# A change to a kernel

A Trainium2 kernel in raw Bass. Each change is traced through the code before it is run; then its result is given, and at the end why.

## The inputs

From the reference program:

~~~python
kernel_name = 'mk_perceiver_d1_seqx_r4_1b18ce'
~~~

The reference program's inputs, by name, type and shape:

~~~text
x: float32 [16, 64, 256]
ctx_1024: float32 [16, 1601, 256]
L0_xattn_Wq: float32 [256, 256]
L0_xattn_bq: float32 [256]
L0_xattn_Wk: float32 [256, 256]
L0_xattn_bk: float32 [256]
L0_xattn_Wv: float32 [256, 256]
L0_xattn_bv: float32 [256]
L0_xattn_Wo: float32 [256, 256]
L0_xattn_bo: float32 [256]
L0_attn_W_in: float32 [1160, 256]
L0_attn_W_conv: float32 [512, 1, 4]
L0_attn_b_conv: float32 [512]
L0_attn_A_log: float32 [8, 64, 64]
L0_attn_D: float32 [8, 64]
L0_attn_dt_bias: float32 [8]
L0_attn_norm_w: float32 [512]
L0_attn_W_out: float32 [256, 512]
L0_ffn_Ws1: float32 [256, 1024]
L0_ffn_bs1: float32 [1024]
L0_ffn_Ws2: float32 [512, 256]
L0_ffn_bs2: float32 [256]
L0_ffn_We1: float32 [12, 256, 1536]
L0_ffn_be1: float32 [12, 1536]
L0_ffn_We2: float32 [12, 768, 256]
L0_ffn_be2: float32 [12, 256]
L0_ffn_Wr: float32 [256, 12]
L0_ffn_br: float32 [12]
~~~

## The kernel

This version passes the check below. Parts that the changes do not touch are left out, as marked.

~~~python
from contextlib import ExitStack
import numpy as np
import concourse.bass as bass
from concourse import mybir
F32 = mybir.dt.float32
F32R = mybir.dt.float32r
BF16 = mybir.dt.bfloat16
U32 = mybir.dt.uint32
ALU = mybir.AluOpType
ACT = mybir.ActivationFunctionType
AX_X = mybir.AxisListType.X
P = 128
NB, L, D = 16, 64, 256
# ... lines 14 to 33 left out
DI, NS, NH, HD = 512, 64, 8, 64
# ... lines 35 to 39 left out
BP = NB // 2
SPT = BP // 2
TB = 16
CH = L // TB
TX, XRING = 4, 2
E, HR, HS = 12, 768, 512
# ... lines 46 to 50 left out
        self.eng, self.sem, self.n = eng, sem, 0
# ... lines 52 to 64 left out
def load_weights(sp, d, sb, a, m, ssm_loaded, slots_cleared):
# ... lines 66 to 72 left out
    sp.dma_start(a["bv"][:, :], d["bv"].partition_broadcast(P)).then_inc(a["loaded"], 16)
    sp.dma_start(a["bo"][:, :], d["bo"].partition_broadcast(P)).then_inc(a["loaded"], 16)
# ... lines 75 to 78 left out
    sp.dma_start(d["x_slots"].rearrange("(t p) d -> p t d", p=P),
                 sb["zeros"][:, :].unsqueeze(1).broadcast_to([P, RTILES, D])).then_inc(slots_cleared, 16)
def load_inputs(nc, d, sb):
    with ExitStack() as ctx:
        loaded = ctx.enter_context(nc.semaphore("l_loaded"))
        made = ctx.enter_context(nc.semaphore("l_made"))
        chain = ctx.enter_context(nc.semaphore("l_chain"))
# ... lines 86 to 113 left out
def layer_norm(nc, sb, tag, xln=None, loads=None, grouped=False):
    with ExitStack() as ctx:
# ... lines 116 to 122 left out
        chain = ctx.enter_context(nc.semaphore(f"{tag}_chain"))
        var_ready = ctx.enter_context(nc.semaphore(f"{tag}_var_ready"))
        rstd_ready = ctx.enter_context(nc.semaphore(f"{tag}_rstd_ready"))
        xln_ready = ctx.enter_context(nc.semaphore(f"{tag}_xln_ready"))
        turned = ctx.enter_context(nc.semaphore(f"{tag}_turned"))
        copied = ctx.enter_context(nc.semaphore(f"{tag}_copied"))
# ... lines 129 to 134 left out
        def _(dve):
# ... lines 136 to 142 left out
            nc.vector.tensor_scalar(vare[:, :], mv[:, :, 1], LN_EPS, None, ALU.add).then_inc(var_ready, 1)
            dve.wait_ge(rstd_ready, 1)
            for t in range(TT):
                nc.vector.tensor_scalar(xln[:, t, :], sb["x"][:, t, :], mv[:, t, 0:1], rstd[:, t:t + 1],
                                        ALU.subtract, ALU.mult).then_inc(xln_ready, 1)
# ... lines 148 to 173 left out
def load_ssm(sp, d, m, loaded):
# ... lines 175 to 184 left out
    for b in range(2):
        for e in range(2):
            sp.dma_start(m["a_raw"][NS * b:NS * (b + 1), e, :], d["a_log"][NS * e:NS * (e + 1), :]).then_inc(loaded, 16)
SSM_LOADS = 15
A_LOADS = 6
def query_projection(nc, sb, a):
    with ExitStack() as ctx:
# ... lines 192 to 194 left out
        scaled = ctx.enter_context(nc.semaphore("q_scaled"))
        done = ctx.enter_context(nc.semaphore("q_done"))
# ... lines 197 to 217 left out
def attention(nc, d, sb, a):
    with ExitStack() as ctx:
        def sbuf(name, shape, dt=F32):
            return ctx.enter_context(nc.sbuf_tensor(name, shape, dt))
        def sem(name):
            return ctx.enter_context(nc.semaphore(name))
# ... lines 224 to 235 left out
        ps_s = [ctx.enter_context(nc.psum_tensor(f"ps_s{i}", [P, 2, 512], F32)) for i in range(2)]
        ps_v = ctx.enter_context(nc.psum_tensor("ps_v", [P, 512], F32))
        ps_k = [ctx.enter_context(nc.psum_tensor(f"ps_k{i}", [P, 512], F32)) for i in range(2)]
        ps_o = ctx.enter_context(nc.psum_tensor("ps_o", [P, 512], F32))
# ... lines 240 to 258 left out
        def pairs(eng, batch, tail=None):
            for par in range(2):
                batch(par, par)
            with eng.Fori(1, NB // 2 - 1) as it:
                for par in range(2):
                    batch(it * 2 + par, par)
            for par in range(2):
                batch(NB - 2 + par, par)
            if tail:
                tail()
# ... lines 269 to 275 left out
        def kept(q):
            c, j, pair = q // 4, q // 2 % 2, q % 2
            return HG * KD * j + HG * c + HQ * pair
        @block.sync
        def _(sp):
# ... lines 281 to 286 left out
            pairs(sp, batch)
        @block.gpsimd
        def _(pool):
            def spread_part(n, par, j):
                pool.tensor_tensor(
                    qbd[par][:, j, :, :],
                    a["qT"][:, j, bass.ds(n * L, L)].unsqueeze(1).broadcast_to([P, HG, L]),
                    sb["gmask"][:, :].unsqueeze(2).broadcast_to([P, HG, L]), ALU.mult).then_inc(qbd_ready, 1)
            def scale_values(g, par, t):
# ... lines 296 to 300 left out
                pool.tensor_tensor(vn[0:rows, slot, :].rearrange("p (h e) -> p h e", h=H),
                                   vb[0:rows, slot, :].rearrange("p (h e) -> p h e", h=H),
                                   rz[0:rows, i, :].unsqueeze(2).broadcast_to([rows, H, DH]), ALU.mult)\
                    .then_inc(vn_ready, 1)
            def batch(n, par):
# ... lines 306 to 308 left out
                for t in range(NT):
# ... lines 310 to 316 left out
                    pool.tensor_tensor(half[0:rows, :, :], prob[0:rows, slot, :, 0:L // 2],
                                       prob[0:rows, slot, :, L // 2:L], ALU.add).then_inc(half_ready, 1)
# ... lines 319 to 321 left out
                    pool.tensor_tensor(quarter[0:rows, i, :, :], half[0:rows, :, 0:L // 4],
                                       half[0:rows, :, L // 4:L // 2], ALU.add).then_inc(quarter_ready, 1)
# ... lines 324 to 328 left out
            pairs(pool, batch, tail)
        @block.scalar
        def _(act):
# ... lines 332 to 336 left out
            def batch(n, par):
# ... lines 338 to 340 left out
                for t in range(NT):
# ... lines 342 to 346 left out
                    nc.scalar.activation(prob[0:rows, slot, :, :], prob[0:rows, slot, :, :], ACT.Exp)\
                        .then_inc(exp_ready, 1)
            act.wait_ge(a["loaded"], 16 * A_LOADS)
            pairs(act, batch)
        @block.tensor
        def _(pe):
# ... lines 353 to 362 left out
            def values_product(g, n, par, t, back):
# ... lines 364 to 368 left out
                for q in range(H // HQ):
                    j, c = q % (HC // HQ), q // (HC // HQ)
                    ins = nc.tensor.matmul(ps_o[HQ * DH * j:HQ * DH * (j + 1), c * HQ * L:(c + 1) * HQ * L],
                                           vn[0:rows, slot, HQ * DH * q:HQ * DH * (q + 1)],
                                           prob[0:rows, slot, kept(q):kept(q) + HQ, :].rearrange("p h l -> p (h l)"),
# ... lines 374 to 376 left out
            def batch(n, par):
# ... lines 378 to 380 left out
                for t in range(NT):
# ... lines 382 to 395 left out
                    for c in range(KD):
                        for j in range(P // GR):
                            group = slice(GR * j, GR * (j + 1))
                            ins = nc.tensor.matmul(ps_s[i][0:rows, j, c * HG * L:(c + 1) * HG * L],
# ... lines 400 to 411 left out
            pairs(pe, batch, tail)
        @block.vector
        def _(dve):
            def sum_tile(g, par, t):
# ... lines 416 to 419 left out
                nc.vector.tensor_reduce(z[0:rows, i, :], quarter[0:rows, i, :, :], AX_X, ALU.add)\
# ... lines 421 to 428 left out
            def take_output(n):
                o = ps_o[:, 0:KD * HQ * L].rearrange("p (c i l) -> p (c i) l", c=KD, i=HQ)
# ... lines 431 to 433 left out
                nc.vector.tensor_tensor(
                    otmp[:, :, :, :].rearrange("p c i l -> p (c i) l"), o,
                    sb["qmask"][:, :].unsqueeze(2).broadcast_to([P, KD * HQ, L]), ALU.mult).then_inc(o_masked, 1)
            def fold_output(n):
                dve.wait_ge(o_masked, n + 1)
                nc.vector.tensor_reduce(a["oT"][:, :, bass.ds(n * L, L)],
                                        otmp[:, :, :, :].rearrange("p c i l -> p c l i"), AX_X, ALU.add)\
                    .then_inc(o_read, 1)
            def batch(n, par):
                for t in range(NT):
# ... lines 444 to 452 left out
                    nc.vector.tensor_tensor(vb[0:rows, slot, :], ps_v[0:rows, 0:D], a["bv"][0:rows, :], ALU.add)\
# ... lines 454 to 462 left out
                    nc.vector.tensor_tensor(prob[0:rows, slot, :, :], scores,
                                            mx[0:rows, slot, :].unsqueeze(2).broadcast_to([rows, H, L]),
                                            ALU.subtract).then_inc(sub_ready, 1)
# ... lines 466 to 477 left out
            pairs(dve, batch, tail)
def output_projection(nc, sb, a):
    with ExitStack() as ctx:
        ps = ctx.enter_context(nc.psum_tensor("op_ps", [P, TT, 512], F32))
        biased = ctx.enter_context(nc.semaphore("op_biased"))
        done = ctx.enter_context(nc.semaphore("op_done"))
# ... lines 484 to 492 left out
        def _(dve):
            for t in range(TT):
                nc.vector.tensor_tensor(sb["x"][:, t, :], sb["x"][:, t, :], a["bo"][:, :], ALU.add).then_inc(biased, 1)
            for t in range(TT):
                dve.wait_ge(done, t + 1)
                dve.wait_ge(biased, t + 1)
                nc.vector.tensor_tensor(sb["x"][:, t, :], sb["x"][:, t, :], ps[:, t, 0:D], ALU.add)
def tokens_of(g):
    return slice(P * g, P * (g + 1))
def by_batch(v, Q):
    return v.rearrange("p (c q b l) -> p q b c l", c=CH, q=2, l=TB)[:, Q, :, :, :]
def load_rows(sp, m, s, i, x_loaded):
    k, ch, t = i % XRING, i * TX // TB, i * TX % TB
    for r in range(4):
        for b in range(2):
            row = 32 * r + NTERM * b
            for part, first, rep in ((0, 0, 3), (1, 3, 2), (2, 5, 1)):
                sp.dma_start(m["x_rows"][row + first:row + first + rep, k, :, :],
                             s["x"][part, ch, :, 2 * r + b, t:t + TX, :].rearrange("q l c -> q (l c)")
                             .partition_broadcast(rep)).then_inc(x_loaded[k], 16)
ROW_LOADS = 24
def load_b_rows(sp, m, s, b_loaded):
    for r in range(4):
        for b in range(2):
            row = 32 * r + NTERM * b
            for first, parts in ((0, 3), (3, 2), (5, 1)):
                for q in range(2):
                    sp.dma_start(m["b_rows"][row + first:row + first + parts, q, :, NS * b:NS * (b + 1)]
                                 .rearrange("k (c l) n -> k c l n", c=CH),
                                 s["b"][0:parts, :, q, 2 * r + b, :, :]).then_inc(b_loaded, 16)
B_LOADS = 48
def ssm_projections(nc, d, sb, m, f, s, loaded, dt_spread, b_loaded, x_loaded):
    with ExitStack() as ctx:
        def sbuf(name, shape, dt=F32):
            return ctx.enter_context(nc.sbuf_tensor(name, shape, dt))
        def sem(name):
            return ctx.enter_context(nc.semaphore(name))
        XPS = 4
        conv = sbuf("conv", [P, 2, NB, L])
        dt_v = sbuf("dt_v", [P, BP, NH])
        dt_a = sbuf("dt_a", [P, BP, NH])
        xp = sbuf("xp", [P, XPS, PARTS, DI], BF16)
        b3 = sbuf("b3", [P, PARTS, BP, NS], BF16)
        ps = [ctx.enter_context(nc.psum_tensor(f"sp_ps{i}", [P, 2, 512], F32)) for i in range(4)]
        product = sem("sp_product")
        dt_taken = sem("sp_dt_taken")
        dt_act = sem("sp_dt_act")
        dt_ready = sem("sp_dt_ready")
# ... lines 541 to 548 stand in the diff
        x_ready = sem("sp_x_ready")
        b_high, b_left, b_middle, b_low = sem("sp_b_high"), sem("sp_b_left"), sem("sp_b_middle"), sem("sp_b_low")
        x_high, x_left, x_middle, x_low = sem("sp_x_high"), sem("sp_x_left"), sem("sp_x_middle"), sem("sp_x_low")
        b_stored = sem("sp_b_stored")
        x_stored = [sem(f"sp_x_stored{i}") for i in range(XPS)]
        blank = sem("sp_blank")
        cz_first = sem("sp_cz_first")
        cleared, made, left_bias = sem("sp_cleared"), sem("sp_made"), sem("sp_left_bias")
# ... lines 557 to 559 left out
        jobs = [("dt", 0)] + [("x", c) for c in range(XC)] + [("b", 0), ("c", 0), ("z", 0)] \
            + [("turn", i) for i in range(BP // 2)] + [("z", i) for i in range(1, BP // 2)]
        def job(kind, c=0):
            return jobs.index((kind, c))
        def out_of(eng, j):
            kind, c = jobs[j]
            if kind == "dt":
                eng.wait_ge(dt_taken, 1)
# ... lines 568 to 577 left out
        def banks(kind, c=0):
            return ps[job(kind, c) % 4][:, :, :].rearrange("p a s -> p (a s)")
# ... lines 580 to 582 left out
        def _(pool):
            pool.memset(m["b_rows"][:, :, :, :].rearrange("p q l n -> p (q l n)").bitcast(F32), 0.0).then_inc(blank, 1)
            pool.memset(m["cz"][:, :, :], 0.0).then_inc(blank, 1)
            clear_biases(pool, f, cleared)
            build_routing(pool, f, made)
            bias_parts(pool, sb, f, left_bias)
        @block.sync
        def _(sp):
            load_experts(sp, d, f, cleared)
# ... lines 592 to 604 stand in the diff
            sp.wait_ge(blank, 1)
            sp.wait_ge(b_stored, 16 * PARTS)
            load_b_rows(sp, m, s, b_loaded)
            for g in range(BP):
                sp.wait_ge(x_low, g + 1)
                sp.dma_start(s["x"][:, g // 2, g % 2, :, :, :].rearrange("k b l c -> (b l) k c"), xp[:, g % XPS, :, :])\
                  .then_inc(x_stored[g % XPS], 16)
                if g == 3:
# ... lines 613 to 616 left out
            for i in range(XPS):
                sp.wait_ge(x_stored[i], 16 * BP // XPS)
        @block.tensor
        def _(pe):
            pe.wait_ge(loaded, SSM_LOADS * 16)
            for j, (kind, c) in enumerate(jobs):
                if j >= 4:
                    out_of(pe, j - 4)
                if kind == "x" or kind == "c":
                    w = m["wzx"][:, :, DI + c * P:DI + (c + 1) * P] if kind == "x" else m["wc"][:, :, :]
# ... lines 627 to 630 left out
                elif kind == "dt" or kind == "b":
                    w, n = (m["wdt"], NH) if kind == "dt" else (m["wb"], NS)
                    for q in range(BP):
# ... lines 634 to 637 left out
                elif kind == "z":
                    for i in range(2):
                        for k in range(KD):
                            ins = nc.tensor.matmul(ps[j % 4][:, i, :], sb["xlnT"][:, k, tokens_of(2 * c + i)],
                                                   m["wzx"][:, k, 0:DI], start=(k == 0), stop=(k == KD - 1))
# ... lines 643 to 651 left out
        def _(act):
            def conv_first(c):
# ... lines 654 to 656 left out
                nc.scalar.activation(conv[:, c % 2, :, :].rearrange("p b l -> p (b l)"), banks("x", c), ACT.Identity,
                                     bias=m["convb"][:, c:c + 1], scale=m["convw"][:, c, 3:4]).then_inc(conv_bias, 1)
            def silu_x(c):
                act.wait_ge(conv_done, c + 1)
                for Q in range(2):
                    nc.scalar.activation(by_batch(m["xs"][:, c, :], Q),
                                         conv[:, c % 2, 8 * Q:8 * Q + 8, :].rearrange("p b (c l) -> p b c l", c=CH),
# ... lines 664 to 667 left out
                    nc.scalar.activation(m["zs"][:, 2 * c + i, :], half("z", c, i), ACT.Silu).then_inc(z_ready, 1)
            def high(q):
                act.wait_ge(product, job("turn", q // 2) + 1)
                if q >= XPS:
                    act.wait_ge(x_stored[q % XPS], 16 * (q // XPS))
                nc.scalar.copy(xp[:, q % XPS, 0, :], half("turn", q // 2, q % 2)).then_inc(x_high, 1)
            def middle(q):
                act.wait_ge(x_left, q + 1)
# ... lines 676 to 682 stand in the diff
            dc.link(nc.scalar.activation(dt_a[:, :, :], dt_a[:, :, :], ACT.Exp, scale=-1.0))
            dc.link(nc.scalar.activation(dt_a[:, :, :], dt_a[:, :, :], ACT.Ln, bias=1.0))
            conv_first(0)
            conv_first(1)
            for c in range(XC):
                silu_x(c)
                if c + 2 < XC:
                    conv_first(c + 2)
                if c == 1:
                    act.wait_ge(product, job("b") + 1)
                    b = banks("b")[:, 0:BP * NS].rearrange("p (q n) -> p q n", q=BP)
                    nc.scalar.copy(b3[:, 0, :, :], b).then_inc(b_high, 1)
                if c == 2:
                    act.wait_ge(b_left, 1)
                    b = banks("b")[:, 0:BP * NS].rearrange("p (q n) -> p q n", q=BP)
                    nc.scalar.copy(b3[:, 1, :, :], b).then_inc(b_middle, 1)
                    act.wait_ge(product, job("c") + 1)
                    for e in range(2):
                        rows = slice(NS * e, NS * (e + 1))
                        v = banks("c")[rows, :].rearrange("p (q e l) -> p q e l", e=2, l=L)
# ... lines 703 to 706 left out
            for e in range(2):
                place_c(nc, m, e, slice(0, BP), 0).then_inc(cz_first, 1)
            high(0)
            high(1)
            for q in range(BP):
                middle(q)
                if q + 2 < BP:
                    high(q + 2)
            for c in range(1, BP // 2):
                gates(c)
        @block.vector
        def _(dve):
            cc = Chain(dve, conv_chain)
            def convolve(c):
                dve.wait_ge(conv_bias, c + 1)
                x4 = banks("x", c).rearrange("p (b l) -> p b l", b=NB)
                for k in range(1, 4):
                    out = conv[:, c % 2, :, k:L]
                    ins = nc.vector.scalar_tensor_tensor(out=out, in0=x4[:, :, 0:L - k],
                                                         scalar=m["convw"][:, c, 3 - k:4 - k], in1=out,
                                                         op0=ALU.mult, op1=ALU.add)
                    if k < 3:
                        cc.link(ins)
                ins.then_inc(conv_done, 1)
            def leave(q):
                v = half("turn", q // 2, q % 2)
                dve.wait_ge(x_high, q + 1)
                nc.vector.tensor_tensor(v, v, xp[:, q % XPS, 0, :], ALU.subtract).then_inc(x_left, 1)
            def low(q):
# ... lines 736 to 752 stand in the diff
                if c == 2:
                    dve.wait_ge(b_high, 1)
                    nc.vector.tensor_tensor(b, b, b3[:, 0, :, :], ALU.subtract).then_inc(b_left, 1)
                if c == 3:
                    dve.wait_ge(b_middle, 1)
                    nc.vector.tensor_tensor(b3[:, 2, :, :], b, b3[:, 1, :, :], ALU.subtract).then_inc(b_low, 1)
            leave(0)
            leave(1)
            for q in range(BP):
                low(q)
                if q + 2 < BP:
                    leave(q + 2)
def place_c(nc, m, e, pairs, ch):
    rows = slice(NS * e, NS * (e + 1))
    return nc.scalar.copy(m["cz"][rows, pairs, TB * e:TB * e + 33 * (TB - 1) + 1:33],
                          m["CT"][rows, pairs, TB * ch:TB * (ch + 1)])
def state_space(nc, sb, m, s, dt_spread, b_loaded, x_loaded):
    with ExitStack() as ctx:
        def sbuf(name, shape, dt=F32):
# ... lines 772 to 788 stand in the diff
        y_full = sem("m_y_full")
        y_taken = sem("m_y_taken")
        squared = sem("m_squared")
        summed = sem("m_summed")
        c_placed = sem("m_c_placed")
        block = ctx.enter_context(nc.Block())
        def at(k):
            return k // SPT, k % SPT
        def pairs(k):
            return slice(2 * (k % SPT), 2 * (k % SPT) + 2)
        def flat(v):
            return v.rearrange("p a c -> p (a c)")
        def last_of(ch, Q):
            return SPT * (TB * (ch + 1) - 1) + 2 * Q + 1
        @block.sync
        def _(sp):
# ... lines 805 to 825 stand in the diff
                    place_c(nc, m, e, slice(4 * Q, 4 * Q + 4), ch).then_inc(c_placed, 1)
            def squares(g):
                act.wait_ge(y_taken, g + 1)
# ... lines 829 to 848 stand in the diff
        def _(pe):
            def inputs(k):
# ... lines 851 to 863 stand in the diff
            def outputs(k):
                t, q = at(k)
                ch, tt, Q = t // TB, t % TB, q // 2
                pe.wait_ge(state_ready, k + 1)
                if tt == 0 and ch and q % 2 == 0:
                    pe.wait_ge(c_placed, 4 * (ch - 1) + 2 * Q + 2)
                    pe.wait_ge(y_taken, 2 * (ch - 1) + Q + 1)
                for i in range(2):
                    pair = 2 * q + i
                    j = pair % 4
                    ins = nc.tensor.matmul(ps_y[Q][32 * j:32 * j + 32, :], m["cz"][:, pair, 32 * tt:32 * tt + 32],
                                           state[:, pair, :], start=(tt == 0), stop=False, skip_group_check=True)
                ins.then_inc(y_added, 1)
                if tt == TB - 1 and q % 2 == 1:
                    for c in range(XC):
                        ins = nc.tensor.matmul(ps_y[Q][:, c * P:(c + 1) * P], m["xs"][:, c, tokens_of(2 * ch + Q)],
                                               m["skip"][:, c, :], start=False, stop=True, skip_group_check=True)
                    ins.then_inc(y_full, 1)
            pe.wait_ge(b_loaded, 16 * B_LOADS)
            for k in range(STEPS + YLAG):
                if k < STEPS:
                    inputs(k)
                if k >= YLAG:
                    outputs(k - YLAG)
        @block.vector
        def _(dve):
            def take_output(g):
                dve.wait_ge(y_full, g + 1)
                nc.vector.tensor_tensor(m["zs"][:, g, :], ps_y[g % 2][:, :], m["zs"][:, g, :], ALU.mult)\
                    .then_inc(y_taken, 1)
            def sum_squares(g):
                dve.wait_ge(squared, g + 1)
# ... lines 896 to 913 stand in the diff
                    sum_squares(2 * (t // TB - 1) + q // 2)
            for Q in range(2):
                take_output(2 * (CH - 1) + Q)
            for Q in range(2):
                sum_squares(2 * (CH - 1) + Q)
def ssm_output(nc, sb, m):
    with ExitStack() as ctx:
        G = 2 * CH
        ms = ctx.enter_context(nc.sbuf_tensor("so_ms", [P, G], F32))
        rr = ctx.enter_context(nc.sbuf_tensor("so_rr", [P, G], F32))
        ps_t = [ctx.enter_context(nc.psum_tensor(f"so_ps_t{i}", [P, XC, P], F32)) for i in range(4)]
        ps = ctx.enter_context(nc.psum_tensor("so_ps", [P, TT, D], F32))
        scaled = ctx.enter_context(nc.semaphore("so_scaled"))
        mean_ready = ctx.enter_context(nc.semaphore("so_mean_ready"))
        rr_ready = ctx.enter_context(nc.semaphore("so_rr_ready"))
        normed = ctx.enter_context(nc.semaphore("so_normed"))
        turned = ctx.enter_context(nc.semaphore("so_turned"))
        y_ready = ctx.enter_context(nc.semaphore("so_y_ready"))
        product = ctx.enter_context(nc.semaphore("so_product"))
        block = ctx.enter_context(nc.Block())
        order = [2 * ch + Q for Q in range(2) for ch in range(CH)]
# ... lines 935 to 940 left out
        def _(pe):
# ... lines 942 to 949 left out
            for t in range(TT):
                pe.wait_ge(y_ready, CH * (t // 4 + 1))
# ... lines 952 to 956 left out
        def _(dve):
            nc.vector.tensor_scalar(ms[:, :], m["ss"][:, :], 1.0 / DI, RMS_EPS, ALU.mult, ALU.add)\
                .then_inc(mean_ready, 1)
            for c in range(XC):
                nc.vector.tensor_scalar(m["w_out"][:, c, :], m["w_out"][:, c, :], m["nw"][:, c:c + 1], None, ALU.mult)\
                    .then_inc(scaled, 1)
            for j, g in enumerate(order):
                dve.wait_ge(turned, j + 1)
                out = m["xs"][:, :, :].rearrange("p c (b l) -> p c b l", l=L)
                nc.vector.tensor_copy(out[:, :, 8 * (g % 2):8 * (g % 2) + 8, TB * (g // 2):TB * (g // 2 + 1)],
                                      ps_t[j % 4][:, :, :].rearrange("p c (b l) -> p c b l", l=TB)).then_inc(y_ready, 1)
            for t in range(TT):
                dve.wait_ge(product, t // 2 * 2 + 2)
                nc.vector.tensor_tensor(sb["x"][:, t, :], ps[:, t, :], sb["x"][:, t, :], ALU.add)
# ... lines 971 to 974 left out
def load_experts(sp, d, f, cleared):
    sp.dma_start(f["wr"][:, :, :], d["wr"].rearrange("(c p) n -> p c n", p=P)).then_inc(f["wr_loaded"], 16)
    sp.dma_start(f["br"][:, :], d["br"].partition_broadcast(P)).then_inc(f["wr_loaded"], 16)
# ... lines 978 to 988 left out
def build_routing(pool, f, made):
    def iota(out, pattern, mult=0):
        return pool.iota(out, pattern=pattern, base=0, channel_multiplier=mult, allow_small_or_imprecise_dtypes=True)
# ... lines 992 to 1003 left out
    for i in range(3):
        rows = slice(32 * i, 32 * i + 32)
# ... lines 1006 to 1008 left out
def bias_parts(pool, sb, f, chain):
    c = Chain(pool, chain)
    def zero(rows):
        return sb["zeros"][rows, 0:1].broadcast_to([32, 2 * HR + D])
    pool.wait_ge(f["bias_loaded"], 16 * 12)
    for i in range(3):
        rows = [slice(r, r + 32) for r in range(32 * i, 96, 32)]
        c.link(pool.tensor_tensor(f["biases"][rows[0], :], f["bias"][rows[0], :], zero(rows[0]), ALU.add))
        for r in rows[1:]:
            c.link(pool.tensor_tensor(f["rounded"][r, :], f["bias"][r, :], zero(r), ALU.add))
            c.link(pool.tensor_tensor(f["bias"][r, :], f["bias"][r, :], f["rounded"][r, :], ALU.subtract))
def experts(nc, d, sb, f):
    with ExitStack() as ctx:
        def sbuf(name, shape, dt=F32):
            return ctx.enter_context(nc.sbuf_tensor(name, shape, dt))
        def sem(name):
            return ctx.enter_context(nc.semaphore(name))
        logit = sbuf("logit", [P, TT, E])
        top = sbuf("top", [P, TT, 8])
        at = sbuf("at", [P, TT, 8], U32)
# ... lines 1029 to 1039 left out
        place = sbuf("place", [P, TT, E])
# ... lines 1041 to 1061 left out
        ps_a = [ctx.enter_context(nc.psum_tensor(f"e_ps_a{i}", [P, 512], F32)) for i in range(2)]
        ps_g = [ctx.enter_context(nc.psum_tensor(f"e_ps_g{i}", [P, 512], F32)) for i in range(2)]
        ps_h = [ctx.enter_context(nc.psum_tensor(f"e_ps_h{i}", [P, 512], F32)) for i in range(2)]
        ps_y = ctx.enter_context(nc.psum_tensor("e_ps_y", [P, 512], F32))
        ps_x = ctx.enter_context(nc.psum_tensor("e_ps_x", [P, 512], F32))
# ... lines 1067 to 1161 left out
        def _(pe):
            def up(kind, T, turn, b, half):
# ... lines 1164 to 1177 left out
                for j, ps, col, done in ((1, ps_g, n // 2 + half * w, gates_done), (0, ps_a, half * w, values_done)):
                    nc.tensor.matmul(ps[half][:, 0:w], biases, f["biases"][:, col:col + w], start=True, stop=False)
                    for k in range(KD):
                        for i, (rows, part) in enumerate(passes):
                            weights = part[half][:, 2 * k + j, :] if part else f["ws1"][:, k, col:col + w]
# ... lines 1183 to 1233 left out
            def count():
                pe.wait_ge(taken_ready, 1)
                nc.tensor.matmul(ps_r, f["before"][:, :], f["taken"][:, :, :].rearrange("p t e -> p (t e)"),
                                 start=True, stop=False,
                                 skip_group_check=True)
                for t in range(TT):
                    ins = nc.tensor.matmul(
                        ps_r[:, (t + 1) * E:].rearrange("p (t e) -> p t e", e=E), f["all"][:, :],
                        f["taken"][:, t:t + 1, :].broadcast_to([P, TT - t, E]), start=False, stop=(t == TT - 1),
# ... lines 1243 to 1258 left out
        def _(act):
# ... lines 1260 to 1279 left out
            def one(kind, T, turn, b):
# ... lines 1281 to 1291 left out
                if kind == "shared" and T == 1:
                    act.wait_ge(mine_ready, 1)
                    nc.scalar.copy(sel[:, :, :], mine[:, :].unsqueeze(2).broadcast_to([96, RTILES, P]))\
# ... lines 1295 to 1298 left out
            nc.scalar.activation(ex[:, :], diff[:, :], ACT.Exp).then_inc(ex_ready, 1)
            all_tiles(act, one, tail)
        @block.vector
        def _(dve):
            c = Chain(dve, chain)
            def choose():
                dve.wait_ge(logits_ready, 1)
                c.link(nc.vector.tensor_tensor(logit[:, :, :], ps_l.rearrange("p (t e) -> p t e", t=TT),
                                               f["br"][:, :].unsqueeze(1).broadcast_to([P, TT, E]), ALU.add))
                c.link(nc.vector.tensor_scalar(logit[:, :, :], logit[:, :, :], 1.0 / TAU, None, ALU.mult))
# ... lines 1309 to 1311 left out
                nc.vector.tensor_tensor(diff[:, :], top[:, :, 1], top[:, :, 0], ALU.subtract).then_inc(diff_ready, 1)
                for t in range(TT):
                    c.did(nc.vector.max_index(at[:, t, :], top[:, t, :], logit[:, t, :]))
                c.wait()
                c.link(nc.vector.tensor_copy(atf[:, :, :], at[:, :, 0:2]))
                c.link(nc.vector.tensor_tensor(
                    pick[:, :, :, :].rearrange("p t i e -> p (t i) e"),
                    f["experts"][:, :].unsqueeze(1).broadcast_to([P, TT * 2, E]),
                    atf[:, :, :].rearrange("p t i -> p (t i)").unsqueeze(2).broadcast_to([P, TT * 2, E]), ALU.is_equal))
                nc.vector.tensor_tensor(f["taken"][:, 0:TT, :], pick[:, :, 0, :], pick[:, :, 1, :], ALU.add)\
                    .then_inc(taken_ready, 1)
            def weigh():
                dve.wait_ge(ex_ready, 1)
                c.link(nc.vector.tensor_scalar(den[:, :], ex[:, :], 1.0, None, ALU.add))
                c.link(nc.vector.reciprocal(share[:, :, 0], den[:, :]))
                c.link(nc.vector.tensor_tensor(share[:, :, 1], ex[:, :], share[:, :, 0], ALU.mult))
            def assign_tiles():
                dve.wait_ge(rank_ready, 1)
                c.link(nc.vector.tensor_copy(rank[:, :, :].rearrange("p t e -> p (t e)"), ps_r))
                c.link(nc.vector.tensor_tensor(above[:, :, :], rank[:, TT, :].unsqueeze(2).broadcast_to([P, E, TT]),
                                               f["full"][:, :].unsqueeze(1).broadcast_to([P, E, TT]), ALU.is_gt))
                c.link(nc.vector.tensor_reduce(tiles[:, :], above[:, :, :], AX_X, ALU.add))
                c.link(nc.vector.tensor_tensor_scan(upto[:, :], f["one"][:, :], tiles[:, :], 0.0, ALU.mult, ALU.add))
            def assign_owners():
                c.link(nc.vector.tensor_tensor(passed[:, :, :],
                                               f["tile_no"][:, :].unsqueeze(2).broadcast_to([P, RTILES, E]),
                                               upto[:, :].unsqueeze(1).broadcast_to([P, RTILES, E]), ALU.is_ge))
                c.link(nc.vector.tensor_reduce(owner[:, :], passed[:, :, :], AX_X, ALU.add))
                c.link(nc.vector.tensor_scalar(owner[:, :], owner[:, :], float(E - 1), None, ALU.min))
                c.link(nc.vector.tensor_scalar(weight_row_f[:, :], owner[:, :], float(P), f["row"][:, 0:1],
                                               ALU.mult, ALU.add))
# ... lines 1343 to 1345 left out
            def assign_rows():
                c.link(nc.vector.tensor_tensor(first[:, :], upto[:, :], tiles[:, :], ALU.subtract))
                c.link(nc.vector.scalar_tensor_tensor(out=place[:, :, :],
                                                      in0=first[:, :].unsqueeze(1).broadcast_to([P, TT, E]),
                                                      scalar=float(P), in1=rank[:, 0:TT, :], op0=ALU.mult, op1=ALU.add))
                for i in range(2):
                    c.did(nc.vector.tensor_tensor(placed[:, :, i, :], pick[:, :, i, :], place[:, :, :], ALU.mult))
                c.wait()
                c.link(nc.vector.tensor_reduce(slot_f[:, :, :].rearrange("p t i -> p (t i)"),
                                               placed[:, :, :, :].rearrange("p t i e -> p (t i) e"), AX_X, ALU.add))
                nc.vector.tensor_copy(slot[:, :], slot_f[:, :, :].rearrange("p t i -> p (t i)")).then_inc(slot_ready, 1)
            def multiply(kind, T, turn, b, half):
# ... lines 1358 to 1362 left out
                nc.vector.tensor_tensor(hid[:, half, 0:w], ps_a[half][:, 0:w], gel[:, half, 0:w], ALU.mult)\
                    .then_inc(hid_done, 1)
            def take_x_low(T, turn, b):
                dve.wait_ge(xTh_ready, T - TT + 1)
                nc.vector.tensor_tensor(xTl[b][:, :, :].rearrange("p c s -> p (c s)"), ps_x[:, 0:D],
                                        xTh[b][:, :, :].rearrange("p c s -> p (c s)").bitcast(F32), ALU.subtract)\
                    .then_inc(xT_ready, 1)
            def split_low(T, turn, b, half):
                dve.wait_ge(high_done, (T - TT) * 2 + half + 1)
                nc.vector.tensor_tensor(w1l[half][:, :, :], columns(w1[b], half), w1h[half][:, :, :].bitcast(F32),
                                        ALU.subtract).then_inc(split_done, 1)
            def take_y(kind, T, turn, b):
                dve.wait_ge(down_done, T * 2 + 2)
                if kind == "shared":
                    nc.vector.tensor_tensor(sb["x"][:, T, :], sb["x"][:, T, :], ps_y[:, 0:D], ALU.add)\
# ... lines 1378 to 1398 left out
            def tail():
                take_y("routed", TT + RTILES - 1, RTILES // BUFS - 1, BUFS - 1)
                for t in range(TT):
                    dve.wait_ge(y_back[t], 32)
                    for i in range(2):
                        if i == 1:
                            c.wait()
                        ins = nc.vector.scalar_tensor_tensor(out=sb["x"][:, t, :], in0=back[:, t, i, :],
                                                             scalar=share[:, t, i:i + 1], in1=sb["x"][:, t, :],
                                                             op0=ALU.mult, op1=ALU.add)
# ... lines 1409 to 1413 left out
def perceiver_layer(nc, d):
    with ExitStack() as ctx:
        def sbuf(name, shape, dt=F32, to=ctx):
            return to.enter_context(nc.sbuf_tensor(name, shape, dt))
# ... lines 1418 to 1421 left out
        slots_cleared = ctx.enter_context(nc.semaphore("slots_cleared"))
        f = {n: ctx.enter_context(nc.semaphore(n)) for n in ("wr_loaded", "bias_loaded", "ws_loaded")}
# ... lines 1424 to 1429 left out
        with ExitStack() as ssm:
            ssm_loaded = ssm.enter_context(nc.semaphore("ssm_loaded"))
            m = {n: sbuf(n, s, dt, to=ssm) for n, s, dt in (
                ("wzx", [P, KD, 2 * DI], F32), ("wb", [P, KD, NS], F32), ("wc", [P, KD, P], F32),
                ("wdt", [P, KD, NH], F32), ("convw", [P, XC, 4], F32), ("convb", [P, XC], F32), ("dtb", [P, NH], F32),
                ("a_raw", [P, 2, DI // 2], F32), ("dskip", [P, XC], F32), ("nw", [P, XC], F32),
                ("w_out", [P, XC, D], F32))}
            s = {n: nc.dram_tensor(f"ssm_{n}", shape, dt, kind="Internal").ap() for n, shape, dt in (
                ("x", (PARTS, CH, 2, 8, TB, DI), BF16), ("b", (PARTS, CH, 2, 8, TB, NS), BF16),
                ("dt", (CH, 2, 8, TB, NH), F32))}
            with ExitStack() as part:
                a = {n: part.enter_context(nc.semaphore(f"a_{n}")) for n in ("q_loaded", "loaded")}
                a["ctx_loaded"] = [[part.enter_context(nc.semaphore(f"ctx_loaded{b}_{h}")) for h in range(2)]
                                   for b in range(2)]
                a["ctxT"] = [sbuf(f"ctxT{b}", [P, KD, S], to=part) for b in range(2)]
                a.update({n: sbuf(n, s, to=part) for n, s in (
# ... lines 1446 to 1453 left out
                output_projection(nc, sb, a)
            layer_norm(nc, sb, "ln2", grouped=True)
            f.update({n: sbuf(n, s, dt, to=ssm) for n, s, dt in (
                ("ws1", [P, KD, 2 * HS], F32), ("ws2", [P, HS // P, D], F32))})
            with ExitStack() as part:
                m.update({n: sbuf(n, s, dt, to=part) for n, s, dt in (
                    ("xs", [P, XC, TOK], F32), ("zs", [P, 2 * CH, DI], F32), ("CT", [P, BP, L], F32),
# ... lines 1461 to 1467 stand in the diff
                ssm_output(nc, sb, m)
            f["xln"] = m["wzx"][:, :, :].rearrange("p k n -> p (k n)").rearrange("p (t d) -> p t d", t=TT)
            layer_norm(nc, sb, "ln3", f["xln"])
            experts(nc, d, sb, f)
def kernel(**inputs):
    import numpy as _np
    import concourse.bacc as _bacc
# ... lines 1475 to 1479 left out
    lay = {
# ... lines 1481 to 1487 left out
        "a_log": g["L0_attn_A_log"].reshape(NH, HD // 2, 2, NS).transpose(2, 3, 0, 1).reshape(P, XC * UNITS),
# ... lines 1489 to 1508 left out
    return r.results[0]["out_0_dram"].reshape(NB, L, D)
~~~

## The check

Each version is built for the chip and then run in the instruction-level simulator with its race detector on. The run must end, and the outputs must be finite and agree with the reference within bounds. A version can fail by a data race, a semaphore race, a deadlock, NaN or inf, wrong values, a read of memory that it has not written, or a refusal by the build. The simulator fills memory that was never written with NaN and refuses most reads of bytes that still belong to an earlier tile.

## Change 1, to the kernel above

~~~diff
--- before.py
+++ after.py
@@ -541,8 +541,6 @@
         dt_stored = sem("sp_dt_stored")
         c_taken = sem("sp_c_taken")
         z_ready = sem("sp_z_ready")
-        a_exp = sem("sp_a_exp")
-        a_ready = sem("sp_a_ready")
         conv_bias = sem("sp_conv_bias")
         conv_chain = sem("sp_conv_chain")
         conv_done = sem("sp_conv_done")
@@ -592,13 +590,13 @@
             sp.wait_ge(dt_ready, 1)
             sp.dma_start(s["dt"].rearrange("c q b l h -> (b l) (c q) h"), dt_a[:, :, :]).then_inc(dt_stored, 16)
             sp.wait_ge(dt_stored, 16)
-            for b in range(2):
-                for Q in range(2):
-                    for c in range(CH):
+            for c in range(CH):
+                for b in range(2):
+                    for Q in range(2):
                         sp.dma_start(m["dt"][NS * b:NS * (b + 1), 4 * Q:4 * Q + 4, TB * c:TB * (c + 1), :]
                                      .rearrange("p q l h -> p q (l h)"),
                                      s["dt"][c, Q, b::2, :, :].rearrange("q l h -> q (l h)")
-                                     .partition_broadcast(NS)).then_inc(dt_spread, 16)
+                                     .partition_broadcast(NS)).then_inc(dt_spread[c], 16)
             sp.wait_ge(b_low, 1)
             for k in range(PARTS):
                 sp.dma_start(s["b"][k].rearrange("c q b l n -> (b l) (c q) n"), b3[:, k, :, :]).then_inc(b_stored, 16)
@@ -676,7 +674,7 @@
                 nc.scalar.copy(xp[:, q % XPS, 1, :], half("turn", q // 2, q % 2)).then_inc(x_middle, 1)
             act.wait_ge(loaded, SSM_LOADS * 16)
             nc.scalar.activation(m["A"][:, :].rearrange("p (h k e) -> p e h k", h=NH, e=2),
-                                 m["a_raw"][:, :, :].rearrange("p e (h k) -> p e h k", h=NH), ACT.Exp).then_inc(a_exp, 1)
+                                 m["a_raw"][:, :, :].rearrange("p e (h k) -> p e h k", h=NH), ACT.Exp)
             act.wait_ge(dt_taken, 1)
             dc = Chain(act, dt_act)
             dc.link(nc.scalar.activation(dt_a[:, :, :], dt_v[:, :, :], ACT.Abs))
@@ -736,17 +734,16 @@
                 dve.wait_ge(x_middle, q + 1)
                 nc.vector.tensor_tensor(xp[:, q % XPS, 2, :], half("turn", q // 2, q % 2), xp[:, q % XPS, 1, :],
                                         ALU.subtract).then_inc(x_low, 1)
-            dve.wait_ge(a_exp, 1)
-            nc.vector.tensor_scalar(m["A"][:, :], m["A"][:, :], -1.0, None, ALU.mult).then_inc(a_ready, 1)
             for c in range(XC):
                 nc.vector.tensor_scalar(m["skip"][:, c, :], sb["ident"][:, :], m["dskip"][:, c:c + 1], None, ALU.mult)
             dve.wait_ge(product, job("dt") + 1)
-            nc.vector.tensor_tensor(dt_v[:, :, :], banks("dt")[:, 0:BP * NH].rearrange("p (q h) -> p q h", q=BP),
-                                    m["dtb"][:, :].unsqueeze(1).broadcast_to([P, BP, NH]), ALU.add)\
-                .then_inc(dt_taken, 1)
+            nc.vector.scalar_tensor_tensor(out=dt_v[:, :, :],
+                                           in0=banks("dt")[:, 0:BP * NH].rearrange("p (q h) -> p q h", q=BP), scalar=-1.0,
+                                           in1=m["dtb"][:, :].unsqueeze(1).broadcast_to([P, BP, NH]),
+                                           op0=ALU.mult, op1=ALU.subtract).then_inc(dt_taken, 1)
             dve.wait_ge(dt_act, 3)
             nc.vector.scalar_tensor_tensor(out=dt_a[:, :, :], in0=dt_v[:, :, :], scalar=0.0, in1=dt_a[:, :, :],
-                                           op0=ALU.max, op1=ALU.add).then_inc(dt_ready, 1)
+                                           op0=ALU.min, op1=ALU.subtract).then_inc(dt_ready, 1)
             for c in range(XC):
                 convolve(c)
                 b = banks("b")[:, 0:BP * NS].rearrange("p (q n) -> p q n", q=BP)
@@ -772,17 +769,21 @@
             return ctx.enter_context(nc.sbuf_tensor(name, shape, dt))
         def sem(name):
             return ctx.enter_context(nc.semaphore(name))
-        EXPS, YLAG = 3, 2
+        EXPS, YLAG, ON_DVE = 3, 2, SPT - 1
+        PIECES = [(i, h) for i in range(2) for h in range(NH)]
         STEPS = L * SPT
         state = sbuf("state", [P, BP, DI])
         expo = sbuf("expo", [P, EXPS, 2, DI])
+        direct = sbuf("direct", [P, 2, 2, DI])
         square = sbuf("square", [P, DI])
-        ps_a = [ctx.enter_context(nc.psum_tensor(f"ps_a{i}", [P, 2, 512], F32)) for i in range(2)]
-        ps_u = ctx.enter_context(nc.psum_tensor("ps_u", [P, 2, 512], F32))
+        ps_a = ctx.enter_context(nc.psum_tensor("ps_a", [P, 2, 512], F32))
+        ps_u = [ctx.enter_context(nc.psum_tensor(f"ps_u{i}", [P, 2, 512], F32)) for i in range(2)]
         ps_y = [ctx.enter_context(nc.psum_tensor(f"ps_y{i}", [P, 512], F32)) for i in range(2)]
         expo_ready = sem("m_expo_ready")
         decay_ready = sem("m_decay_ready")
         kept = sem("m_kept")
+        direct_ready = sem("m_direct_ready")
+        pool_kept = sem("m_pool_kept")
         u_ready = sem("m_u_ready")
         state_ready = sem("m_state_ready")
         y_added = sem("m_y_added")
@@ -805,21 +806,57 @@
             for i in range(XRING, L // TX):
                 sp.wait_ge(u_ready, SPT * TX * (i - XRING + 1))
                 load_rows(sp, m, s, i, x_loaded)
+        def number(t, q):
+            return ON_DVE * (t - 1) + q
         @block.gpsimd
         def _(pool):
-            pool.wait_ge(dt_spread, 32)
-            for k in range(SPT, STEPS):
-                t, q = at(k)
-                i = k - SPT
-                if i >= EXPS:
-                    pool.wait_ge(decay_ready, i - EXPS + 1)
-                pool.tensor_tensor(expo[:, i % EXPS, :, :].rearrange("p a (h c) -> p a h c", h=NH),
+            def exponent(t, q):
+                n = number(t, q)
+                if t == 1 and q == 0 or t % TB == 0 and q == 0:
+                    pool.wait_ge(dt_spread[t // TB], 16 * 4)
+                if n >= EXPS:
+                    pool.wait_ge(decay_ready, n - EXPS + 1)
+                pool.tensor_tensor(expo[:, n % EXPS, :, :].rearrange("p a (h c) -> p a h c", h=NH),
                                    m["A"][:, :].rearrange("p (h c) -> p h c", h=NH).unsqueeze(1)
                                    .broadcast_to([P, 2, NH, HD]),
-                                   m["dt"][:, pairs(k), t, :].unsqueeze(3).broadcast_to([P, 2, NH, HD]), ALU.mult)\
+                                   m["dt"][:, 2 * q:2 * q + 2, t, :].unsqueeze(3).broadcast_to([P, 2, NH, HD]), ALU.mult)\
                     .then_inc(expo_ready, 1)
+            def keep(t):
+                q = SPT - 1
+                h = flat(state[:, 2 * q:2 * q + 2, :])
+                pool.wait_ge(direct_ready, t)
+                pool.wait_ge(state_ready, SPT * t)
+                pool.wait_ge(y_added, SPT * t)
+                pool.tensor_tensor(h, flat(direct[:, t % 2, :, :]), h, ALU.mult).then_inc(pool_kept, 1)
+            for q in range(ON_DVE):
+                exponent(1, q)
+            for t in range(1, L):
+                for q in range(ON_DVE):
+                    if q == 1:
+                        keep(t)
+                    if t + 1 < L:
+                        exponent(t + 1, q)
         @block.scalar
         def _(act):
+            def decay(t, q):
+                n = number(t, q)
+                act.wait_ge(expo_ready, n + 1)
+                if n:
+                    act.wait_ge(kept, n)
+                nc.scalar.activation(flat(ps_a[:, :, :]), flat(expo[:, n % EXPS, :, :]), ACT.Exp).then_inc(decay_ready, 1)
+            def pieces(t, part):
+                if part[0] == 0:
+                    if t == 1 or t % TB == 0:
+                        act.wait_ge(dt_spread[t // TB], 16 * 4)
+                    if t > 2:
+                        act.wait_ge(pool_kept, t - 2)
+                for j in part:
+                    i, h = PIECES[j]
+                    c = slice(HD * h, HD * (h + 1))
+                    ins = nc.scalar.activation(direct[:, t % 2, i, c], m["A"][:, c], ACT.Exp,
+                                               scale=m["dt"][:, 2 * (SPT - 1) + i, t, h:h + 1])
+                if part[-1] == len(PIECES) - 1:
+                    ins.then_inc(direct_ready, 1)
             def place(ch, Q):
                 act.wait_ge(y_added, last_of(ch - 1, Q) + 1)
                 for e in range(2):
@@ -829,20 +866,26 @@
                 if g:
                     act.wait_ge(summed, g)
                 nc.scalar.activation(square[:, :], m["zs"][:, g, :], ACT.Square).then_inc(squared, 1)
-            for k in range(SPT, STEPS):
-                t, q = at(k)
-                i = k - SPT
-                act.wait_ge(expo_ready, i + 1)
-                if i >= 2:
-                    act.wait_ge(kept, i - 1)
-                nc.scalar.activation(flat(ps_a[i % 2][:, :, :]), flat(expo[:, i % EXPS, :, :]), ACT.Exp)\
-                    .then_inc(decay_ready, 1)
+            decay(1, 0)
+            pieces(1, range(0, len(PIECES)))
+            for t in range(1, L):
+                more = t + 1 < L
+                decay(t, 1)
                 if t % TB == 0:
-                    if q in (1, 3):
-                        place(t // TB, q // 2)
+                    place(t // TB, 0)
+                if more:
+                    pieces(t + 1, range(0, 5))
+                decay(t, 2)
+                if more:
+                    pieces(t + 1, range(5, 10))
+                    decay(t + 1, 0)
+                if t % TB == 0:
+                    place(t // TB, 1)
                 if t % TB == 1 and t > TB:
-                    if q in (0, 2):
-                        squares(2 * (t // TB - 1) + q // 2)
+                    for Q in range(2):
+                        squares(2 * (t // TB - 1) + Q)
+                if more:
+                    pieces(t + 1, range(10, len(PIECES)))
             for Q in range(2):
                 squares(2 * (CH - 1) + Q)
         @block.tensor
@@ -851,13 +894,13 @@
                 t, q = at(k)
                 if t % TX == 0 and q == 0:
                     pe.wait_ge(x_loaded[t // TX % XRING], 16 * ROW_LOADS * (t // TX // XRING + 1))
-                if k:
-                    pe.wait_ge(state_ready, k)
+                if k >= 2:
+                    pe.wait_ge(state_ready, k - 1)
                 for i in range(2):
                     pair = 2 * q + i
                     r = pair % 4
                     rows = slice(32 * r, 32 * r + 2 * NTERM)
-                    ins = nc.tensor.matmul(ps_u[:, i, :], m["b_rows"][rows, pair // 4, t, :],
+                    ins = nc.tensor.matmul(ps_u[k % 2][:, i, :], m["b_rows"][rows, pair // 4, t, :],
                                            m["x_rows"][rows, t // TX % XRING, pair // 4, (t % TX) * DI:(t % TX + 1) * DI],
                                            start=True, stop=True)
                 ins.then_inc(u_ready, 1)
@@ -896,18 +939,21 @@
                 nc.vector.tensor_reduce(m["ss"][:, g:g + 1], square[:, :], AX_X, ALU.add).then_inc(summed, 1)
             for k in range(STEPS):
                 t, q = at(k)
-                i = k - SPT
                 h = flat(state[:, pairs(k), :])
                 if t:
-                    dve.wait_ge(decay_ready, i + 1)
-                    dve.wait_ge(y_added, k - SPT + 1)
-                    nc.vector.tensor_tensor(h, flat(ps_a[i % 2][:, :, :]), h, ALU.mult).then_inc(kept, 1)
-                    dve.wait_ge(kept, i + 1)
+                    if q < ON_DVE:
+                        n = number(t, q)
+                        dve.wait_ge(decay_ready, n + 1)
+                        dve.wait_ge(y_added, k - SPT + 1)
+                        nc.vector.tensor_tensor(h, flat(ps_a[:, :, :]), h, ALU.mult).then_inc(kept, 1)
+                        dve.wait_ge(kept, n + 1)
+                    else:
+                        dve.wait_ge(pool_kept, t)
                     dve.wait_ge(u_ready, k + 1)
-                    nc.vector.tensor_tensor(h, flat(ps_u[:, :, :]), h, ALU.add).then_inc(state_ready, 1)
+                    nc.vector.tensor_tensor(h, flat(ps_u[k % 2][:, :, :]), h, ALU.add).then_inc(state_ready, 1)
                 else:
                     dve.wait_ge(u_ready, k + 1)
-                    nc.vector.tensor_copy(h, flat(ps_u[:, :, :])).then_inc(state_ready, 1)
+                    nc.vector.tensor_copy(h, flat(ps_u[k % 2][:, :, :])).then_inc(state_ready, 1)
                 if t and t % TB == 0 and q % 2 == 0:
                     take_output(2 * (t // TB - 1) + q // 2)
                 if t > TB and t % TB == 1 and q % 2 == 1:
@@ -1461,7 +1507,8 @@
                     ("A", [P, DI], F32), ("dt", [P, BP, L, NH], F32), ("skip", [P, XC, P], F32),
                     ("cz", [P, BP, 32 * TB], F32), ("b_rows", [P, 2, L, P], BF16),
                     ("x_rows", [P, XRING, 2, TX * DI], BF16), ("ss", [P, 2 * CH], F32))})
-                dt_spread, b_loaded = (part.enter_context(nc.semaphore(n)) for n in ("dt_spread", "b_loaded"))
+                b_loaded = part.enter_context(nc.semaphore("b_loaded"))
+                dt_spread = [part.enter_context(nc.semaphore(f"dt_spread{c}")) for c in range(CH)]
                 x_loaded = [part.enter_context(nc.semaphore(f"x_loaded{i}")) for i in range(XRING)]
                 ssm_projections(nc, d, sb, m, f, s, ssm_loaded, dt_spread, b_loaded, x_loaded)
                 state_space(nc, sb, m, s, dt_spread, b_loaded, x_loaded)
~~~

### Trace

1. Hunks in order.
 - Hunk 1: semaphores `sp_a_exp` and `sp_a_ready` go.
 - Hunk 2: the `m["dt"]` loads are ordered chunk first and increment `dt_spread[c]`.
 - Hunk 3: the `m["A"]` Exp loses its increment.
 - Hunk 4: A is no longer negated; `dt_v` takes `in0*-1 - dtb`; `dt_a` takes `min(dt_v,0) - dt_a`.
 - Hunk 5: `ON_DVE = 3`; `direct` [128,2,2,512] F32 is added; `ps_a` becomes single and `ps_u` double; new semaphores `m_direct_ready`, `m_pool_kept`.
 - Hunk 6: Pool gets `exponent` and `keep`; ACT gets `decay` and `pieces`.
 - Hunk 7: the ACT main loop is rewritten.
 - Hunk 8: PE `inputs` waits one step looser and uses `ps_u[k % 2]`.
 - Hunk 9: DVE multiplies only q = 0..2 and waits on `pool_kept` for q = 3.
 - Hunk 10: `dt_spread` becomes a list of four.

2. Sign algebra. Let v be the biased projection. `dt_v` = -v, and Abs gives |v| as before. Exp with scale -1 and Ln with bias 1 give ln(1+e^-|v|). Then min(-v,0) minus that is -softplus(v). With A left positive, the product A·dt equals the former one. No printed line reads `m["dt"]` other than `exponent` and `pieces`, so the flipped sign reaches nothing else in view.

3. Does the lost `a_exp` leave `m["A"]` unordered? Its readers are now Pool and ACT inside the next function, which has its own `nc.Block()`. `m["skip"]` is written on DVE without an increment and read by PE there in the same way, so the Block boundary is what carries both. The removed wait `dve.wait_ge(a_exp, 1)` protected the negation, which is also gone.

4. `dt_spread`: each chunk c receives b × Q = 4 DMAs, 64 in all, and the waits are `16 * 4`. Pool waits for chunk 0 at t=1 and for chunk t//16 at t = 16, 32, 48; ACT does the same in `pieces`. Full counts, one semaphore per chunk: closed. The former threshold of 32 is replaced by a stricter one.

5. Space. PSUM: `ps_a` 2 banks, `ps_u` 4, `ps_y` 2, so 8 of 8. SBUF grows by `direct`, 2·2·512·4 = 8192 bytes per partition. The `f` and `sb` allocations are left out, so the total cannot be formed and nothing is concluded from it.

6. `ps_u` ring. `inputs(k)` waits `state_ready >= k - 1`, meaning steps 0..k-2 have read their slot. Slot k%2 was last read by step k-2. For k=2 the wait is 1, step 0 done. The bank written at k+1 differs from the bank DVE reads at k. Closed by `if k >= 2: pe.wait_ge(state_ready, k - 1)`.

7. `expo` and `ps_a`. `number(t,q)` = 3(t-1)+q. Pool issues n = 0,1,2, then 3,4,5 and so on. n=3 waits `decay_ready` 1, so slot 0 has been read. ACT's `decay` n waits `kept` n, so DVE has finished reading decay n-1 before the single `ps_a` is rewritten. DVE's multiply n waits `decay_ready` n+1. The memory ordering holds; the price is that `decay(n)` now depends on DVE's multiply n-1.

8. `direct` and `keep`. `pieces(t)` fills slot t%2 after `pool_kept >= t-2`, so `keep(t-2)` has read it. Its 16 activations end with one increment; ScalarE is strict FIFO in the Trainium skill's PSUM page. `keep(t)` waits `direct_ready` t, `state_ready` 4t and `y_added` 4t, so step (t-1,3) is both written and read by PE. DVE's add at q=3 waits `pool_kept` t. Pool touches only SBUF here. These accesses are ordered.

9. Do the first trips progress? ACT runs decay n0, pieces(1), n1, pieces(2) first part, n2, second part, n3, third part. n1 needs `kept` 1, which comes from DVE (1,0): `decay_ready` 1 and `y_added` 1. Pool's `keep(1)` needs `y_added` 4, from `outputs(3)` in PE loop 5, which needs steps up to 3. No cycle.

10. t = 16, the chunk change. ACT's `place(1,0)` follows `decay(16,1)`, which needs `kept` of (16,0); DVE's step k=64 needs `y_added` 61. `place(1,0)` itself waits `y_added` 62, from `outputs(61)`. PE `outputs(64)` then gets `c_placed` 2 and `y_taken` 1. `place(1,1)` follows `decay(17,0)`, n=48, needing multiply (16,2), which uses `inputs(66)`, issued before `outputs(64)`. `outputs(66)` gets `c_placed` 4. This passage clears.

11. t = 17: can the squares be reached? On ACT the iteration is, in order: `decay(17,1)`, `pieces(18, 0..4)`, `decay(17,2)`, `pieces(18, 5..9)`, `decay(18,0)`, and only then `squares(0)` and `squares(1)` under `if t % TB == 1 and t > TB`.
 - `decay(18,0)` has n = 3·17 = 51 and executes `act.wait_ge(kept, 51)`.
 - `kept` reaches 51 at DVE's multiply with n = 50, which is (17,2).
 - On DVE, after step (17,1), the condition `t > TB and t % TB == 1 and q % 2 == 1` holds, so `sum_squares(2 * (17 // 16 - 1) + 0)` = `sum_squares(0)` runs.
 - Its first line is `dve.wait_ge(squared, g + 1)`, so `squared >= 1`.
 - The only increments of `squared` come from ACT's `squares`; the first is `squares(0)` at t = 17, behind `decay(18,0)`.
 
 DVE is therefore held before (17,2) until ACT passes `decay(18,0)`, and ACT is held there until DVE executes (17,2).

12. Can anything break that cycle? `more` is true at t=17, so the `decay(18,0)` call is not skipped. No other engine increments `kept` or `squared`. In each queue the wait precedes the needed increment in program order, so no timing helps. The replaced loop placed `squares` at q=0 of t=17, before the decay for q=1 and hence ahead of DVE's wait. `squares(1)` has a further form of the same trouble: it needs `summed` 1 and is followed by DVE's q=3 wait, but that point is not reached.

13. Weighing. The arithmetic, ring slots, PSUM banks and semaphore counts hold as traced. The unseen space total remains a small possibility of an earlier refusal. The mutual wait at t=17 between `kept >= 51` and `squared >= 1` is certain on every schedule, so the forecast is a deadlock.

Verdict before the run: it deadlocks (chance of passing: 3 in 100).

### Result

The version deadlocked.

~~~text
DeadlockException: Deadlock detected!
simulate(): machine quiescent with 44 timeline(s) still parked — deadlock:
  core 0 I-5377: parked on SemWait { wait: SyncWait { sync_type: semaphore, id: 189, ant_name: Some("m_u_ready"), wait_mode: sem_ge_imm, wait_value: Some(80), wait_reg: None }, receive_overhead_ns: 0 }
  core 0 I-5804: parked on SemWait { wait: SyncWait { sync_type: semaphore, id: 185, ant_name: Some("m_decay_ready"), wait_mode: sem_ge_imm, wait_value: Some(52), wait_reg: None }, receive_overhead_ns: 35 }
  core 0 I-6721: parked on SemWait { wait: SyncWait { sync_type: semaphore, id: 186, ant_name: Some("m_kept"), wait_mode: sem_ge_imm, wait_value: Some(51), wait_reg: None }, receive_overhead_ns: 8 }
  core 0 I-8386: parked on SemWait { wait: SyncWait { sync_type: semaphore, id: 190, ant_name: Some("m_state_ready"), wait_mode: sem_ge_imm, wait_value: Some(71), wait_reg: None }, receive_overhead_ns: 29 }
[cut]
~~~

## Trying a fix

Step 11 found it: in the printed part, ACT is parked on `m_kept` 51 at `decay(18, 0)`; DVE's own line, `squared`, is likely in the cut part. `squares(0)` must precede that decay. Moving it keeps the new schedule; `squares(1)` may stay behind it.

~~~diff
--- before.py
+++ after.py
@@ -877,4 +877,6 @@
                     pieces(t + 1, range(0, 5))
                 decay(t, 2)
+                if t % TB == 1 and t > TB:
+                    squares(2 * (t // TB - 1))
                 if more:
                     pieces(t + 1, range(5, 10))
@@ -883,6 +885,5 @@
                     place(t // TB, 1)
                 if t % TB == 1 and t > TB:
-                    for Q in range(2):
-                        squares(2 * (t // TB - 1) + Q)
+                    squares(2 * (t // TB - 1) + 1)
                 if more:
                     pieces(t + 1, range(10, len(PIECES)))
~~~

`decay(17, 2)` needs `kept` 50, from multiply (17,1), ahead of DVE's wait for `squared` 1. `squares(0)` then releases `sum_squares(0)`, multiply (17,2) and `decay(18, 0)`. `squares(1)` gets `summed` 1 and precedes only the q=3 wait. The same holds at t = 33 and 49. No counts or space change. The remaining risk is a race or wrong values that the early halt hid, chiefly in `direct` or the flipped sign. Chance of passing: 88 in 100.

The patched version passed the check.

The run confirms that moving `squares(0)` cures the fault; the patched version was not run on a chip. "`squares(0)` must precede that decay" is too strong: it holds while DVE's order and the single `ps_a` slot are kept. Moving DVE's `sum_squares(0)` behind step (17,2) would also break the cycle. Nothing of the change is given up: `kept` 50 already implies `y_taken` 1, so `squares(0)` waits for nothing new at its place.

## Why change 1 failed

The deciding rule comes from the code: a wait may not stand in its queue ahead of the increment that the other queue needs before it can satisfy that wait.

Before the change `squares(0)` came early in its step, which kept these lines clear, and two `ps_a` slots let a decay run one multiply further ahead. In the new numbering, two slots would have asked `decay(18, 0)` for a `kept` of only 50.

The Trainium skill's page on hangs names unsatisfiable semaphore waits as a cause, so a chip would hang too (not run).

The trace in hindsight. The forecast of a deadlock was right. Step 11 decided it, and its numbers recount correctly.

Step 10 is false in "multiply (16,2), which uses `inputs(66)`". The multiply reads `ps_a` and waits for `decay_ready` 48 and `y_added` 63; `u_ready` 67 gates the add after it. The passage still clears.

Step 12 is false in "`squares(1)` has a further form of the same trouble". The patched version leaves `squares(1)` behind `decay(18, 0)` and passes: its `summed` 1 comes from `sum_squares(0)`, and the multiply (17,2) precedes DVE's wait for `squared` 2 after (17,3).

Reaching t = 17 had already shown that the build accepts the space left open in step 5, and that the t = 16 passage of step 10 proceeds. Step 3 rested on the Block boundary, whose implementation is not printed; the passing run fits it in the simulator only.

To carry over. When a buffer between two engines loses a slot, or side work is moved in the loop, recheck each pair of queues: a side result must be issued before any wait that depends on the other engine having passed its own wait for that result.
